# A change to a kernel

A Trainium2 kernel in Tile. Each change is traced through the code before it is run; then its result is given, and at the end why.

## The kernel

This version passes the check below.

~~~python
from contextlib import ExitStack
import concourse.bass as bass
import concourse.tile as tile
from concourse import mybir
from concourse.masks import make_identity
from concourse._compat import with_exitstack
F32 = mybir.dt.float32
I32 = mybir.dt.int32
AF = mybir.ActivationFunctionType
ALU = mybir.AluOpType
AX = mybir.AxisListType
P = 128
D = 256
NQ = 256
NK = 120
NB = 2
NT = NB * NQ // P
TOK = NB * NQ
CTX = NB * NK
H0, D0 = 16, 64
H1, D1 = 16, 16
NC0 = H0 * D0 // P
NE = 8
VW = 2 * D1
EPS = 1e-5
THRESHOLD = 0.1
ALPHA = 1.702
LIMIT = 7.0
@with_exitstack
def kernel_body(
    ctx: ExitStack,
    tc: tile.TileContext,
    x,
    ctxT,
    g,
    wqT0,
    wkT0,
    wvT0,
    woT0,
    bo0,
    gate_w,
    gate_b,
    expert_w,
    expert_b,
    wq1,
    bq1,
    wk1,
    bk1,
    wv1,
    bv1,
    wo1,
    bo1,
    ridx,
    rw,
    gu_w,
    gu_b,
    dn_w,
    dn_b,
    out,
    n_groups,
):
    nc = tc.nc
    PSUM = bass.MemoryType.PSUM
    const = ctx.enter_context(tc.tile_pool(name="const", bufs=1))
    wp = ctx.enter_context(tc.tile_pool(name="weights", bufs=1))
    xp = ctx.enter_context(tc.tile_pool(name="x", bufs=3))
    cp = ctx.enter_context(tc.tile_pool(name="ctx", bufs=3))
    lnp = ctx.enter_context(tc.tile_pool(name="ln", bufs=2))
    xnp = ctx.enter_context(tc.tile_pool(name="xn", bufs=1))
    t4 = ctx.enter_context(tc.tile_pool(name="t4", bufs=4))
    qp = ctx.enter_context(tc.tile_pool(name="q", bufs=2))
    kp = ctx.enter_context(tc.tile_pool(name="k", bufs=2))
    vp = ctx.enter_context(tc.tile_pool(name="v", bufs=2))
    exp_f = ctx.enter_context(tc.tile_pool(name="exp_f", bufs=4))
    exp_b = ctx.enter_context(tc.tile_pool(name="exp_b", bufs=4))
    atp = ctx.enter_context(tc.tile_pool(name="attnT", bufs=6))
    aop = ctx.enter_context(tc.tile_pool(name="ao", bufs=1))
    bdp = ctx.enter_context(tc.tile_pool(name="bd", bufs=2))
    sm = ctx.enter_context(tc.tile_pool(name="small", bufs=4))
    ps_s = ctx.enter_context(tc.tile_pool(name="ps_s", bufs=2, space=PSUM))
    ps_m = ctx.enter_context(tc.tile_pool(name="ps_m", bufs=4, space=PSUM))
    def mm_psum():
        return ps_m.tile([P, 512], F32, tag="mm", name="mm")
    def t_psum():
        return ps_m.tile([P, 512], F32, tag="mm", name="tp")
    xv = x.rearrange("(b p c) d -> p b (c d)", p=P, c=NQ // P)
    ov = out.rearrange("(b p c) d -> p b (c d)", p=P, c=NQ // P)
    ctxv = ctxT.rearrange("(k p) n -> p k n", p=P)
    def load_group(gi):
        xt = xp.tile([P, NT, D], F32, tag="x", name="xt")
        nc.sync.dma_start(
            out=xt.rearrange("p (b c) d -> p b (c d)", b=NB),
            in_=xv[:, gi * NB : (gi + 1) * NB, :],
        )
        ct = cp.tile([P, 2, CTX], F32, tag="ct", name="ct")
        nc.sync.dma_start(out=ct, in_=ctxv[:, :, gi * CTX : (gi + 1) * CTX])
        return xt, ct
    first = load_group(0)
    def weight(ap, name, k):
        n = ap.shape[-1]
        t = wp.tile([P, k, n], F32, tag=name, name=name)
        nc.sync.dma_start(out=t, in_=ap.rearrange("(k p) n -> p k n", p=P))
        return t
    def rows(ap, name):
        n = ap.shape[-1]
        t = const.tile([P, n], F32, tag=name, name=name)
        nc.sync.dma_start(out=t, in_=ap.partition_broadcast(P))
        return t
    def plain(ap, name, dtype=F32):
        t = const.tile(list(ap.shape), dtype, tag=name, name=name)
        nc.sync.dma_start(out=t, in_=ap)
        return t
    ident = const.tile([P, P], F32, tag="ident", name="ident")
    make_identity(nc, ident)
    mhalf = const.tile([P, NT], F32, tag="mhalf", name="mhalf")
    nc.gpsimd.memset(mhalf, -0.5)
    wk0_s = weight(wkT0, "wk0", 2)
    wv0_s = weight(wvT0, "wv0", 2)
    wq0_s = weight(wqT0, "wq0", 2)
    g_s = rows(g, "g")
    bo0_s = rows(bo0, "bo0")
    wo0_s = weight(woT0, "wo0", NC0)
    gw_s = weight(gate_w, "gw", 2)
    gb_s = rows(gate_b, "gb")
    ew_s = wp.tile([P, 2, NE, D], F32, tag="ew", name="ew")
    for k in range(2):
        nc.sync.dma_start(
            out=ew_s[:, k], in_=expert_w[:, k * P : (k + 1) * P, :].rearrange("e p n -> p e n")
        )
    def padded(ap, name):
        t = const.tile([P, ap.shape[-1]], F32, tag=name, name=name)
        nc.gpsimd.memset(t, 0.0)
        nc.sync.dma_start(out=t[: ap.shape[0], :], in_=ap)
        return t
    eb_s = padded(expert_b, "eb")
    wT = const.tile([P, TOK], F32, tag="wT", name="wT")
    nc.gpsimd.memset(wT, 0.0)
    wq1_s = weight(wq1, "wq1", 2)
    wk1_s = weight(wk1, "wk1", 2)
    wv1_s = weight(wv1, "wv1", 2)
    wo1_s = weight(wo1, "wo1", 2)
    bq1_s = plain(bq1, "bq1")
    bk1_s = plain(bk1, "bk1")
    bv1_s = rows(bv1, "bv1")
    bo1_s = rows(bo1, "bo1")
    tg = const.tile([P, 4], F32, tag="tg", name="tg")
    nc.scalar.activation(tg, g_s, AF.Tanh)
    tg_x0, tg_x1, tg_f0, tg_f1 = (tg[:, i : i + 1] for i in range(4))
    nc.vector.tensor_scalar(bo0_s, bo0_s, tg_x0, None, ALU.mult)
    nc.vector.tensor_scalar(bo1_s, bo1_s, tg_x1, None, ALU.mult)
    hmask8 = const.tile([P, 8], F32, tag="hmask8", name="hmask8")
    nc.gpsimd.memset(hmask8, 1.0)
    nc.gpsimd.affine_select(
        out=hmask8, in_=hmask8, compare_op=ALU.is_ge, fill=0.0,
        base=0, pattern=[[-D1, 8]], channel_multiplier=1,
    )
    nc.gpsimd.affine_select(
        out=hmask8, in_=hmask8, compare_op=ALU.is_ge, fill=0.0,
        base=D1 - 1, pattern=[[D1, 8]], channel_multiplier=-1,
    )
    hmask = const.tile([P, 4], F32, tag="hmask", name="hmask")
    nc.gpsimd.tensor_tensor(hmask, hmask8[:, :4], hmask8[:, 4:], ALU.add)
    vsp = []
    for i in range(2):
        t = const.tile([NK, NB, H1 // 2, 2 * VW], F32, tag=f"vsp{i}", name=f"vsp{i}")
        nc.gpsimd.memset(t, 0.0)
        vsp.append(t)
    def layernorm_T(xt):
        st = lnp.tile([P, NT, 6], F32, tag="st", name="st")
        mv = lnp.tile([P, NT, 2], F32, tag="mv", name="mv")
        for t in range(NT):
            nc.vector.bn_stats(out=st[:, t, :], in_=xt[:, t, :])
            nc.vector.bn_aggr(out=mv[:, t, :], in_=st[:, t, :])
        rstd = lnp.tile([P, NT], F32, tag="rstd", name="rstd")
        nc.gpsimd.tensor_scalar(rstd, mv[:, :, 1], EPS, None, ALU.add)
        nc.gpsimd.tensor_tensor(rstd, rstd, mhalf, ALU.pow)
        yield 0.5
        xn = xnp.tile([P, NT, D], F32, tag="xn", name="xn")
        for t in range(NT):
            nc.vector.tensor_scalar(
                xn[:, t, :], xt[:, t, :], mv[:, t, 0:1], rstd[:, t : t + 1],
                ALU.subtract, ALU.mult,
            )
        yield 0.5
        xnT = t4.tile([P, 2, TOK], F32, tag="t4", name="xnT")
        for k in range(2):
            tp = t_psum()
            for t in range(NT):
                nc.tensor.transpose(
                    tp[:, t * P : (t + 1) * P], xn[:, t, k * P : (k + 1) * P], ident
                )
            nc.scalar.copy(xnT[:, k, :], tp)
            yield 0.5
        return xnT
    def softmax(sp, scale, pool):
        sv = sp[:, :, : 4 * NK].rearrange("p j (c n) -> p j c n", n=NK)
        mx = sm.tile([P, 2, 4], F32, tag="mx", name="mx")
        nc.vector.tensor_reduce(mx, sv, AX.X, ALU.max)
        ex = pool.tile([P, 2, 4, NK], F32, tag="ex", name="ex")
        nc.vector.tensor_tensor(
            ex, sv, mx.unsqueeze(3).to_broadcast([P, 2, 4, NK]), ALU.subtract
        )
        nc.scalar.activation(ex, ex, AF.Exp, scale=scale)
        s = sm.tile([P, 2, 4], F32, tag="sum", name="sum")
        nc.vector.tensor_reduce(s, ex, AX.X, ALU.add)
        nc.vector.reciprocal(s, s)
        nc.gpsimd.tensor_tensor(
            ex, ex, s.unsqueeze(3).to_broadcast([P, 2, 4, NK]), ALU.mult
        )
        return ex
    def transposed(exs, c):
        tp = t_psum()
        for j in range(2):
            for t in range(2):
                o = (j * 2 + t) * P
                nc.tensor.transpose(tp[:NK, o : o + P], exs[t][:, j, c, :], ident)
        aT = atp.tile([NK, 2, NQ], F32, tag="aT", name="aT")
        nc.scalar.copy(aT.rearrange("p j n -> p (j n)"), tp[:NK, :])
        return aT
    def project_out(xt, ts, aoT, w, n, gate):
        ps = mm_psum()
        for i in range(2):
            for c in range(n):
                nc.tensor.matmul(
                    ps[:, i * D : (i + 1) * D],
                    lhsT=aoT[:, c, i * P : (i + 1) * P],
                    rhs=w[:, c, :],
                    start=(c == 0),
                    stop=(c == n - 1),
                )
            if n > 2 and i == 0:
                yield 0.43 * n
        xs = xt[:, ts : ts + 2, :].rearrange("p t d -> p (t d)")
        nc.vector.scalar_tensor_tensor(xs, ps, gate, xs, ALU.mult, ALU.add)
        yield 0.43 * n
    def add_bias(xt, gated_bias):
        nc.gpsimd.tensor_tensor(
            xt, xt, gated_bias.unsqueeze(1).to_broadcast([P, NT, D]), ALU.add
        )
    def context0(ct):
        kT = kp.tile([P, NC0, CTX], F32, tag="kT", name="kT", bufs=1)
        for c2 in range(NC0 // 2):
            ps = mm_psum()
            for i in range(2):
                c = c2 * 2 + i
                for k in range(2):
                    nc.tensor.matmul(
                        ps[:, i * CTX : (i + 1) * CTX],
                        lhsT=wk0_s[:, k, c * P : (c + 1) * P],
                        rhs=ct[:, k, :],
                        start=(k == 0),
                        stop=(k == 1),
                    )
            nc.scalar.copy(
                kT[:, c2 * 2 : c2 * 2 + 2, :].rearrange("p c n -> p (c n)"), ps[:, : 2 * CTX]
            )
            yield 1.6
        vs = []
        for b in range(NB):
            v = vp.tile([NK, H0 * D0], F32, tag="v0", name="v0")
            for n in range(2):
                ps = mm_psum()
                for k in range(2):
                    nc.tensor.matmul(
                        ps[:NK, :],
                        lhsT=ct[:, k, b * NK : (b + 1) * NK],
                        rhs=wv0_s[:, k, n * 512 : (n + 1) * 512],
                        start=(k == 0),
                        stop=(k == 1),
                    )
                nc.scalar.copy(v[:, n * 512 : (n + 1) * 512], ps[:NK, :])
                yield 1.7
            vs.append(v)
        return kT, vs
    def attention0(xt, xnT, kT, vs):
        nch = NC0 // 2
        def queries(b, hf):
            qT = qp.tile([P, nch, NQ], F32, tag="qT", name="qT")
            for c2 in range(nch // 2):
                ps = mm_psum()
                for i in range(2):
                    c = hf * nch + c2 * 2 + i
                    for k in range(2):
                        nc.tensor.matmul(
                            ps[:, i * NQ : (i + 1) * NQ],
                            lhsT=wq0_s[:, k, c * P : (c + 1) * P],
                            rhs=xnT[:, k, b * NQ : (b + 1) * NQ],
                            start=(k == 0),
                            stop=(k == 1),
                        )
                nc.scalar.copy(
                    qT[:, c2 * 2 : c2 * 2 + 2, :].rearrange("p c n -> p (c n)"), ps
                )
                yield 1.7
            return qT
        def scores(b, hf, qT):
            exs = []
            for t in range(2):
                sp = ps_s.tile([P, 2, 512], F32, tag="sp", name="sp")
                for ci in range(nch):
                    for j in range(2):
                        r = slice(j * D0, (j + 1) * D0)
                        nc.tensor.matmul(
                            sp[:, j, ci * NK : (ci + 1) * NK],
                            lhsT=qT[r, ci, t * P : (t + 1) * P],
                            rhs=kT[r, hf * nch + ci, b * NK : (b + 1) * NK],
                            start=True,
                            stop=True,
                        )
                exs.append(softmax(sp, D0**-0.5, exp_f))
                yield 0.9
            return exs
        def attend(b, hf, exs, aoT):
            for c2 in range(nch // 2):
                aTs = []
                for i in range(2):
                    aTs.append(transposed(exs, c2 * 2 + i))
                    yield 0.45
                ps = mm_psum()
                for i in range(2):
                    for j in range(2):
                        h = 2 * (hf * nch + c2 * 2 + i) + j
                        nc.tensor.matmul(
                            ps[j * D0 : (j + 1) * D0, i * NQ : (i + 1) * NQ],
                            lhsT=vs[b][:, h * D0 : (h + 1) * D0],
                            rhs=aTs[i][:, j, :],
                            start=True,
                            stop=True,
                        )
                c = hf * nch + c2 * 2
                nc.scalar.copy(
                    aoT[:, c : c + 2, :], ps.rearrange("p (i n) -> p i n", i=2)
                )
                yield 1.2
        def finish(b, hf, exs):
            yield from attend(b, hf, exs, aoT[b])
            if hf == 1:
                yield from project_out(xt, b * 2, aoT[b], wo0_s, NC0, tg_x0)
        add_bias(xt, bo0_s)
        aoT = {}
        before = None
        for b in range(NB):
            aoT[b] = aop.tile([P, NC0, NQ], F32, tag="ao0", name="ao0")
            for hf in range(2):
                qT = yield from queries(b, hf)
                exs = yield from scores(b, hf, qT)
                if before is not None:
                    yield from finish(*before)
                before = (b, hf, exs)
        yield from finish(*before)
    def add_weighted_bias(xt, w, bias):
        tp = t_psum()
        for t in range(NT):
            nc.tensor.transpose(tp[:NE, t * P : (t + 1) * P], w[:, t, :], ident)
        nc.scalar.copy(wT[:NE, :], tp[:NE, :])
        yield 0.5
        for tt in range(NT // 2):
            ps = mm_psum()
            for i in range(2):
                t = tt * 2 + i
                nc.tensor.matmul(
                    ps[:, i * D : (i + 1) * D],
                    lhsT=wT[:, t * P : (t + 1) * P],
                    rhs=bias,
                    start=True,
                    stop=True,
                )
            xs = xt[:, tt * 2 : tt * 2 + 2, :].rearrange("p t d -> p (t d)")
            nc.vector.tensor_tensor(xs, ps, xs, ALU.add)
            yield 0.9
    def ffn0(xt):
        xnT = yield from layernorm_T(xt)
        ps = mm_psum()
        for t in range(NT):
            for k in range(2):
                nc.tensor.matmul(
                    ps[:, t * NE : (t + 1) * NE],
                    lhsT=xnT[:, k, t * P : (t + 1) * P],
                    rhs=gw_s[:, k, :],
                    start=(k == 0),
                    stop=(k == 1),
                )
        full = [P, NT, NE]
        w = sm.tile(full, F32, tag="w", name="w")
        s = sm.tile([P, NT], F32, tag="ws", name="ws")
        z = sm.tile([P, NT], F32, tag="wz", name="wz")
        wide = s.unsqueeze(2).to_broadcast(full)
        nc.vector.tensor_tensor(
            w, ps[:, : NT * NE].rearrange("p (t e) -> p t e", t=NT),
            gb_s.unsqueeze(1).to_broadcast(full), ALU.add,
        )
        nc.vector.tensor_reduce(s, w, AX.X, ALU.max)
        nc.vector.tensor_tensor(w, w, wide, ALU.subtract)
        nc.scalar.activation(w, w, AF.Exp)
        yield 1.8
        nc.vector.tensor_reduce(s, w, AX.X, ALU.add)
        nc.vector.reciprocal(s, s)
        nc.vector.tensor_tensor(w, w, wide, ALU.mult)
        nc.vector.scalar_tensor_tensor(w, w, THRESHOLD, w, ALU.is_ge, ALU.mult)
        nc.vector.tensor_reduce(s, w, AX.X, ALU.add)
        nc.vector.tensor_scalar(z, s, 0.0, None, ALU.is_equal)
        nc.vector.tensor_tensor(s, s, z, ALU.add)
        nc.vector.reciprocal(s, s)
        nc.vector.tensor_tensor(w, w, wide, ALU.mult)
        nc.vector.tensor_scalar(w, w, tg_f0, None, ALU.mult)
        yield 1.0
        for t in range(NT):
            for e2 in range(NE // 2):
                ps = mm_psum()
                for k in range(2):
                    nc.tensor.matmul(
                        ps,
                        lhsT=xnT[:, k, t * P : (t + 1) * P],
                        rhs=ew_s[:, k, e2 * 2 : e2 * 2 + 2, :].rearrange("p e n -> p (e n)"),
                        start=(k == 0),
                        stop=(k == 1),
                    )
                for i in range(2):
                    e = e2 * 2 + i
                    nc.vector.scalar_tensor_tensor(
                        xt[:, t, :], ps[:, i * D : (i + 1) * D], w[:, t, e : e + 1],
                        xt[:, t, :], ALU.mult, ALU.add,
                    )
                yield 1.7
            if t == 0:
                yield from add_weighted_bias(xt, w, eb_s)
    def context1(ct, v):
        ps = mm_psum()
        for m in range(2):
            for k in range(2):
                nc.tensor.matmul(
                    ps[:, m * CTX : (m + 1) * CTX],
                    lhsT=wk1_s[:, k, m * P : (m + 1) * P],
                    rhs=ct[:, k, :],
                    start=(k == 0),
                    stop=(k == 1),
                )
        kT = kp.tile([P, 2, CTX], F32, tag="kT1", name="kT1", bufs=1)
        for m in range(2):
            nc.scalar.activation(
                kT[:, m, :], ps[:, m * CTX : (m + 1) * CTX], AF.Identity,
                bias=bk1_s[:, m : m + 1],
            )
        yield 1.6
        ps = mm_psum()
        for b in range(NB):
            for k in range(2):
                nc.tensor.matmul(
                    ps[:NK, b * D : (b + 1) * D],
                    lhsT=ct[:, k, b * NK : (b + 1) * NK],
                    rhs=wv1_s[:, k, :],
                    start=(k == 0),
                    stop=(k == 1),
                )
        pv = ps[:NK, :].rearrange("p (b r i d) -> p b r i d", b=NB, i=2, d=D1)
        bv = bv1_s[:NK, :].rearrange("p (r i d) -> p r i d", i=2, d=D1)
        for i in range(2):
            for b in range(NB):
                o = i * (VW + D1)
                nc.vector.tensor_tensor(
                    v[:, b, :, o : o + D1], pv[:, b, :, i, :], bv[:, :, i, :], ALU.add
                )
        yield 1.7
        return kT
    def attention1(xt, kT, v):
        xnT = yield from layernorm_T(xt)
        qT = t4.tile([P, 2, TOK], F32, tag="t4", name="qT1")
        for m in range(2):
            ps = mm_psum()
            for k in range(2):
                nc.tensor.matmul(
                    ps,
                    lhsT=wq1_s[:, k, m * P : (m + 1) * P],
                    rhs=xnT[:, k, :],
                    start=(k == 0),
                    stop=(k == 1),
                )
            nc.scalar.activation(qT[:, m, :], ps, AF.Identity, bias=bq1_s[:, m : m + 1])
            yield 1.7
        aoT = t4.tile([P, 2, TOK], F32, tag="t4", name="ao1")
        add_bias(xt, bo1_s)
        def scores(b, m):
            kbd = bdp.tile([P, 4, NK], F32, tag="kbd", name="kbd")
            nc.gpsimd.tensor_tensor(
                kbd,
                kT[:, m, b * NK : (b + 1) * NK].unsqueeze(1).to_broadcast([P, 4, NK]),
                hmask.unsqueeze(2).to_broadcast([P, 4, NK]),
                ALU.mult,
            )
            exs = []
            for t in range(2):
                o = b * NQ + t * P
                sp = ps_s.tile([P, 2, 512], F32, tag="sp", name="sp")
                for j in range(2):
                    r = slice(j * 64, (j + 1) * 64)
                    nc.tensor.matmul(
                        sp[:, j, : 4 * NK],
                        lhsT=qT[r, m, o : o + P],
                        rhs=kbd[r].rearrange("p h n -> p (h n)"),
                        start=True,
                        stop=True,
                    )
                exs.append(softmax(sp, D1**-0.5, exp_b))
                yield 0.8
            return exs
        def attend(b, m, exs):
            aTs = []
            for c in range(4):
                aTs.append(transposed(exs, c))
                yield 0.45
            ps = mm_psum()
            for c in (0, 2, 1, 3):
                for j in range(2):
                    r, i = j * 2 + c // 2, c % 2
                    nc.tensor.matmul(
                        ps[r * VW : (r + 1) * VW, :NQ],
                        lhsT=v[:, b, m * 4 + r, i * VW : (i + 1) * VW],
                        rhs=aTs[c][:, j, :],
                        start=(i == 0),
                        stop=(i == 1),
                    )
            nc.scalar.copy(aoT[:, m, b * NQ : (b + 1) * NQ], ps[:, :NQ])
            yield 1.2
        def finish(b, m, exs):
            yield from attend(b, m, exs)
            if m == 1:
                yield from project_out(
                    xt, b * 2, aoT[:, :, b * NQ : (b + 1) * NQ], wo1_s, 2, tg_x1
                )
        before = None
        for b in range(NB):
            for m in range(2):
                exs = yield from scores(b, m)
                if before is not None:
                    yield from finish(*before)
                before = (b, m, exs)
        yield from finish(*before)
    def ffn1(xt):
        shape = [P, NT, NE]
        idx = sm.tile([P, NT, 2], I32, tag="idx", name="idx", bufs=1)
        rws = sm.tile(shape, F32, tag="rws", name="rws", bufs=1)
        for b in range(NB):
            tb = slice(b * NQ, (b + 1) * NQ)
            nc.sync.dma_start(
                out=idx[:, b * 2 : b * 2 + 2, :], in_=ridx[tb, :].rearrange("(p c) k -> p c k", p=P)
            )
            nc.sync.dma_start(
                out=rws[:, b * 2 : b * 2 + 2, :], in_=rw[tb, :].rearrange("(p c) e -> p c e", p=P)
            )
        gub_s = plain(gu_b, "gub")
        dnb_s = padded(dn_b, "dnb")
        lane_i = sm.tile([P, NE], I32, tag="lane_i", name="lane_i", bufs=1)
        nc.gpsimd.iota(lane_i, pattern=[[1, NE]], base=0, channel_multiplier=0)
        lane = sm.tile([P, NE], F32, tag="lane", name="lane", bufs=1)
        nc.vector.tensor_copy(lane, lane_i)
        idxf = sm.tile([P, NT, 2], F32, tag="idxf", name="idxf", bufs=1)
        nc.vector.tensor_copy(idxf, idx)
        w = sm.tile(shape, F32, tag="w1", name="w1", bufs=1)
        hit = sm.tile(shape, F32, tag="hit", name="hit", bufs=1)
        for k, o in enumerate((w, hit)):
            nc.vector.tensor_tensor(
                o, lane.unsqueeze(1).to_broadcast(shape),
                idxf[:, :, k : k + 1].to_broadcast(shape), ALU.is_equal,
            )
        nc.vector.tensor_tensor(w, w, hit, ALU.add)
        nc.vector.tensor_tensor(w, w, rws, ALU.mult)
        nc.vector.tensor_scalar(w, w, tg_f1, None, ALU.mult)
        xnT = yield from layernorm_T(xt)
        yield from add_weighted_bias(xt, w, dnb_s)
        for e in range(NE):
            gu = exp_b.tile([P, 2, 2, D], F32, tag="ex", name="gu")
            nc.sync.dma_start(out=gu, in_=gu_w[e].rearrange("(k p) s n -> p k s n", p=P))
            dn = cp.tile([P, 2, D], F32, tag="ct", name="dn")
            nc.sync.dma_start(out=dn, in_=dn_w[e].rearrange("(k p) n -> p k n", p=P))
            hT = t4.tile([P, 2, TOK], F32, tag="t4", name="hT")
            for m in range(2):
                pss = []
                for s in range(2):
                    ps = mm_psum()
                    for k in range(2):
                        nc.tensor.matmul(
                            ps,
                            lhsT=gu[:, k, s, m * P : (m + 1) * P],
                            rhs=xnT[:, k, :],
                            start=(k == 0),
                            stop=(k == 1),
                        )
                    pss.append(ps)
                gate = atp.tile([P, TOK], F32, tag="aT", name="gate")
                up = atp.tile([P, TOK], F32, tag="aT", name="up")
                sig = atp.tile([P, TOK], F32, tag="aT", name="sig")
                nc.vector.tensor_scalar(
                    gate, pss[0], gub_s[:, e, 0, m : m + 1], LIMIT, ALU.add, ALU.min
                )
                nc.vector.tensor_scalar(
                    up, pss[1], gub_s[:, e, 1, m : m + 1], LIMIT, ALU.add, ALU.min
                )
                nc.vector.tensor_scalar(up, up, -LIMIT, 1.0, ALU.max, ALU.add)
                nc.scalar.activation(sig, gate, AF.Sigmoid, scale=ALPHA)
                nc.vector.tensor_tensor(gate, gate, sig, ALU.mult)
                nc.vector.tensor_tensor(hT[:, m, :], up, gate, ALU.mult)
                yield 3.4
            for tt in range(NT // 2):
                ps = mm_psum()
                for i in range(2):
                    t = tt * 2 + i
                    for m in range(2):
                        nc.tensor.matmul(
                            ps[:, i * D : (i + 1) * D],
                            lhsT=hT[:, m, t * P : (t + 1) * P],
                            rhs=dn[:, m, :],
                            start=(m == 0),
                            stop=(m == 1),
                        )
                for i in range(2):
                    t = tt * 2 + i
                    nc.vector.scalar_tensor_tensor(
                        xt[:, t, :], ps[:, i * D : (i + 1) * D], w[:, t, e : e + 1],
                        xt[:, t, :], ALU.mult, ALU.add,
                    )
                yield 1.7
    def front(xt, ct):
        xnT = yield from layernorm_T(xt)
        kT, vs = yield from context0(ct)
        yield from attention0(xt, xnT, kT, vs)
    def back(gi, xt, ct):
        kT = yield from context1(ct, vsp[gi % 2])
        yield from ffn0(xt)
        yield from attention1(xt, kT, vsp[gi % 2])
        if gi == 0:
            yield from ffn1(xt)
        nc.sync.dma_start(
            out=ov[:, gi * NB : (gi + 1) * NB, :],
            in_=xt.rearrange("p (b c) d -> p b (c d)", b=NB),
        )
    def together(*stages):
        live = [[0.0, i, g, total] for i, (g, total) in enumerate(stages)]
        while live:
            s = min(live)
            try:
                s[0] += next(s[2]) / s[3]
            except StopIteration:
                live.remove(s)
    FRONT, BACK, FIRST = 66.0, 63.0, 105.0
    loaded = {0: first}
    for gi in range(n_groups + 1):
        stages = []
        if gi + 1 < n_groups:
            loaded[gi + 1] = load_group(gi + 1)
        if gi > 0:
            stages.append((back(gi - 1, *loaded.pop(gi - 1)), FIRST if gi == 1 else BACK))
        if gi < n_groups:
            stages.append((front(*loaded[gi]), FRONT))
        together(*stages)
def _laid_out(i):
    import numpy as np
    c = np.ascontiguousarray
    a = {k: np.asarray(v) for k, v in i.items()}
    def columns(v):
        return c(v.reshape(-1, P).T)
    gu = a["L1_ffn_gate_up_proj"]
    gub = a["L1_ffn_gate_up_proj_bias"]
    return {
        "x": c(a["x"].reshape(-1, D)),
        "ctxT": c(a["ctx_1024"].reshape(-1, D).T),
        "g": np.concatenate([a["g_xattn"], a["g_ffn"]]),
        "wqT0": c(a["L0_xattn_Wq"].T),
        "wkT0": c(a["L0_xattn_Wk"].T),
        "wvT0": c(a["L0_xattn_Wv"].T),
        "woT0": c(a["L0_xattn_Wo"].T),
        "bo0": c(a["L0_xattn_bo"]),
        "gate_w": c(a["L0_ffn_gate_w"]),
        "gate_b": c(a["L0_ffn_gate_b"]),
        "expert_w": c(a["L0_ffn_expert_w"]),
        "expert_b": c(a["L0_ffn_expert_b"]),
        "wq1": c(a["L1_xattn_wq"]),
        "bq1": columns(a["L1_xattn_bq"]),
        "wk1": c(a["L1_xattn_wk"]),
        "bk1": columns(a["L1_xattn_bk"]),
        "wv1": c(a["L1_xattn_wv"]),
        "bv1": c(a["L1_xattn_bv"]),
        "wo1": c(a["L1_xattn_wo"]),
        "bo1": c(a["L1_xattn_bo"]),
        "ridx": c(a["L1_ffn_router_indices"]),
        "rw": c(a["L1_ffn_routing_weights"]),
        "gu_w": c(gu.reshape(NE, D, D, 2).transpose(0, 1, 3, 2)),
        "gu_b": c(gub.reshape(NE, 2, P, 2).transpose(2, 0, 3, 1)),
        "dn_w": c(a["L1_ffn_down_proj"]),
        "dn_b": c(a["L1_ffn_down_proj_bias"]),
    }
def _program(arrays, n_tokens, n_groups):
    import concourse.bacc as bacc
    nc = bacc.Bacc("TRN2", target_bir_lowering=False, num_devices=1)
    args = [
        nc.dram_tensor(f"in_{k}", v.shape, mybir.dt.from_np(v.dtype), kind="ExternalInput").ap()
        for k, v in arrays.items()
    ]
    args.append(nc.dram_tensor("out_x", (n_tokens, D), F32, kind="ExternalOutput").ap())
    with tile.TileContext(nc) as tc:
        kernel_body(tc, *args, n_groups=n_groups)
    return nc
def kernel(**inputs):
    from concourse.bass_utils import run_bass_kernel_spmd
    arrays = _laid_out(inputs)
    n = arrays["x"].shape[0]
    nc = _program(arrays, n, n // TOK)
    r = run_bass_kernel_spmd(nc, [{f"in_{k}": v for k, v in arrays.items()}], core_ids=[0])
    return r.results[0]["out_x"].reshape(n // NQ, NQ, D)
~~~

## The check

Each version is built for the chip and then run in the instruction-level simulator with its race detector on. The run must end, and the outputs must be finite and agree with the reference within bounds. A version can fail by a data race, a semaphore race, a deadlock, NaN or inf, wrong values, a read of memory that it has not written, or a refusal by the build. The simulator fills memory that was never written with NaN and refuses most reads of bytes that still belong to an earlier tile. Tile gives a tile its slot at its first write; tiles of one tag take their slots in the order in which the code first writes them, while other ready work may be reordered; a deadlock over slots is found when the kernel is built. The race detector takes semaphore waits and drains, with what follows from them, as order. Queue order serves between TensorE's matmuls and transposes, except in the row-tile case below; on another engine it does not order a compute instruction's write after an earlier compute instruction's read, whatever the distance. It also counts as data races, when nothing orders them, two engines on one PSUM bank and 32-partition quadrant, reads included; two matmuls from different row tiles of one tiling mode into one bank and quadrant; and two Pool instructions in which different Q7 cores both read or both write the same 16 partitions, the cores being counted from each operand's start partition. A wait on an engine's compute instruction covers its earlier compute instructions. Most reads of SBUF or PSUM bytes last written under another tensor's name are refused, padding included.

## Change 1, to the kernel above

~~~diff
--- before.py
+++ after.py
@@ -22,6 +22,7 @@
 NC0 = H0 * D0 // P
 NE = 8
 VW = 2 * D1
+EW = 32
 EPS = 1e-5
 THRESHOLD = 0.1
 ALPHA = 1.702
@@ -120,21 +121,27 @@
     g_s = rows(g, "g")
     bo0_s = rows(bo0, "bo0")
     wo0_s = weight(woT0, "wo0", NC0)
-    gw_s = weight(gate_w, "gw", 2)
-    gb_s = rows(gate_b, "gb")
+    gw_s = wp.tile([P, 2, EW], F32, tag="gw", name="gw")
+    nc.gpsimd.memset(gw_s, 0.0)
+    nc.sync.dma_start(out=gw_s[:, :, :NE], in_=gate_w.rearrange("(k p) n -> p k n", p=P))
+    gb_s = const.tile([P, 1], F32, tag="gb", name="gb")
+    nc.gpsimd.memset(gb_s, 0.0)
+    for t in range(NT):
+        nc.sync.dma_start(out=gb_s[t * EW : t * EW + NE, :], in_=gate_b)
     ew_s = wp.tile([P, 2, NE, D], F32, tag="ew", name="ew")
     for k in range(2):
         nc.sync.dma_start(
             out=ew_s[:, k], in_=expert_w[:, k * P : (k + 1) * P, :].rearrange("e p n -> p e n")
         )
-    def padded(ap, name):
-        t = const.tile([P, ap.shape[-1]], F32, tag=name, name=name)
+    def strips(ap, name):
+        t = const.tile([P, 2, D], F32, tag=name, name=name)
         nc.gpsimd.memset(t, 0.0)
-        nc.sync.dma_start(out=t[: ap.shape[0], :], in_=ap)
-        return t
-    eb_s = padded(expert_b, "eb")
-    wT = const.tile([P, TOK], F32, tag="wT", name="wT")
-    nc.gpsimd.memset(wT, 0.0)
+        for i in range(NT):
+            nc.sync.dma_start(out=t[i * EW : i * EW + NE, i % 2, :], in_=ap)
+        return t.rearrange("p i d -> p (i d)")
+    eb_s = strips(expert_b, "eb")
+    w_s = const.tile([P, NT, EW], F32, tag="w_s", name="w_s")
+    nc.gpsimd.memset(w_s, 0.0)
     wq1_s = weight(wq1, "wq1", 2)
     wk1_s = weight(wk1, "wk1", 2)
     wv1_s = weight(wv1, "wv1", 2)
@@ -350,47 +357,43 @@
         yield from finish(*before)
     def add_weighted_bias(xt, w, bias):
         tp = t_psum()
-        for t in range(NT):
-            nc.tensor.transpose(tp[:NE, t * P : (t + 1) * P], w[:, t, :], ident)
-        nc.scalar.copy(wT[:NE, :], tp[:NE, :])
-        yield 0.5
-        for tt in range(NT // 2):
-            ps = mm_psum()
-            for i in range(2):
-                t = tt * 2 + i
-                nc.tensor.matmul(
-                    ps[:, i * D : (i + 1) * D],
-                    lhsT=wT[:, t * P : (t + 1) * P],
-                    rhs=bias,
-                    start=True,
-                    stop=True,
-                )
-            xs = xt[:, tt * 2 : tt * 2 + 2, :].rearrange("p t d -> p (t d)")
-            nc.vector.tensor_tensor(xs, ps, xs, ALU.add)
-            yield 0.9
+        nc.tensor.transpose(tp[:, :P], w.rearrange("p t e -> p (t e)"), ident)
+        wT = lnp.tile([P, P], F32, tag="wT", name="wT")
+        nc.scalar.copy(wT, tp[:, :P])
+        yield 0.2
+        pss = [mm_psum() for _ in range(2)]
+        for h in range(2):
+            r = slice(h * 2 * EW, (h + 1) * 2 * EW)
+            nc.tensor.matmul(pss[h], lhsT=wT[r, :], rhs=bias[r, :], start=True, stop=True)
+        for h in range(2):
+            xs = xt[:, h * 2 : h * 2 + 2, :].rearrange("p t d -> p (t d)")
+            nc.vector.tensor_tensor(xs, pss[h], xs, ALU.add)
+        yield 1.2
     def ffn0(xt):
         xnT = yield from layernorm_T(xt)
         ps = mm_psum()
-        for t in range(NT):
-            for k in range(2):
+        for k in range(2):
+            for t in range(NT):
                 nc.tensor.matmul(
-                    ps[:, t * NE : (t + 1) * NE],
-                    lhsT=xnT[:, k, t * P : (t + 1) * P],
-                    rhs=gw_s[:, k, :],
+                    ps[t * EW : (t + 1) * EW, :P],
+                    lhsT=gw_s[:, k, :],
+                    rhs=xnT[:, k, t * P : (t + 1) * P],
                     start=(k == 0),
                     stop=(k == 1),
                 )
+        lg = lnp.tile([P, P], F32, tag="lg", name="lg")
+        nc.scalar.activation(lg, ps[:, :P], AF.Identity, bias=gb_s)
+        yield 0.6
+        tp = t_psum()
+        nc.tensor.transpose(tp[:, :P], lg, ident)
+        logits = tp[:, :P].rearrange("p (t e) -> p t e", t=NT)[:, :, :NE]
         full = [P, NT, NE]
-        w = sm.tile(full, F32, tag="w", name="w")
+        w = w_s[:, :, :NE]
         s = sm.tile([P, NT], F32, tag="ws", name="ws")
         z = sm.tile([P, NT], F32, tag="wz", name="wz")
         wide = s.unsqueeze(2).to_broadcast(full)
-        nc.vector.tensor_tensor(
-            w, ps[:, : NT * NE].rearrange("p (t e) -> p t e", t=NT),
-            gb_s.unsqueeze(1).to_broadcast(full), ALU.add,
-        )
-        nc.vector.tensor_reduce(s, w, AX.X, ALU.max)
-        nc.vector.tensor_tensor(w, w, wide, ALU.subtract)
+        nc.vector.tensor_reduce(s, logits, AX.X, ALU.max)
+        nc.vector.tensor_tensor(w, logits, wide, ALU.subtract)
         nc.scalar.activation(w, w, AF.Exp)
         yield 1.8
         nc.vector.tensor_reduce(s, w, AX.X, ALU.add)
@@ -423,7 +426,7 @@
                     )
                 yield 1.7
             if t == 0:
-                yield from add_weighted_bias(xt, w, eb_s)
+                yield from add_weighted_bias(xt, w_s, eb_s)
     def context1(ct, v):
         ps = mm_psum()
         for m in range(2):
@@ -548,14 +551,16 @@
                 out=rws[:, b * 2 : b * 2 + 2, :], in_=rw[tb, :].rearrange("(p c) e -> p c e", p=P)
             )
         gub_s = plain(gu_b, "gub")
-        dnb_s = padded(dn_b, "dnb")
+        dnb_s = strips(dn_b, "dnb")
         lane_i = sm.tile([P, NE], I32, tag="lane_i", name="lane_i", bufs=1)
         nc.gpsimd.iota(lane_i, pattern=[[1, NE]], base=0, channel_multiplier=0)
         lane = sm.tile([P, NE], F32, tag="lane", name="lane", bufs=1)
         nc.vector.tensor_copy(lane, lane_i)
         idxf = sm.tile([P, NT, 2], F32, tag="idxf", name="idxf", bufs=1)
         nc.vector.tensor_copy(idxf, idx)
-        w = sm.tile(shape, F32, tag="w1", name="w1", bufs=1)
+        w_r = sm.tile([P, NT, EW], F32, tag="w1", name="w1", bufs=1)
+        nc.gpsimd.memset(w_r, 0.0)
+        w = w_r[:, :, :NE]
         hit = sm.tile(shape, F32, tag="hit", name="hit", bufs=1)
         for k, o in enumerate((w, hit)):
             nc.vector.tensor_tensor(
@@ -566,7 +571,7 @@
         nc.vector.tensor_tensor(w, w, rws, ALU.mult)
         nc.vector.tensor_scalar(w, w, tg_f1, None, ALU.mult)
         xnT = yield from layernorm_T(xt)
-        yield from add_weighted_bias(xt, w, dnb_s)
+        yield from add_weighted_bias(xt, w_r, dnb_s)
         for e in range(NE):
             gu = exp_b.tile([P, 2, 2, D], F32, tag="ex", name="gu")
             nc.sync.dma_start(out=gu, in_=gu_w[e].rearrange("(k p) s n -> p k s n", p=P))
~~~

### Trace

1. Hunks.
- `EW = 32`; `NT * EW = 4 * 32 = 128 = P`.
- `gw_s` becomes `[P, 2, 32]`, zeroed, columns 0:8 loaded. `gb_s` becomes `[P, 1]`, zeroed, four DMAs into partitions `t*32 : t*32+8`.
- `strips` replaces `padded`: `[P, 2, 256]`, zeroed, four DMAs. Const `wT` goes; const `w_s` `[P, 4, 32]` comes, zeroed.
- `add_weighted_bias`: one transpose, `wT` in `lnp`, two `mm` tiles, two K=64 matmuls.
- `ffn0`: gate matmuls with swapped operands into partition strips of one `mm` tile, `lg` in `lnp`, a transpose, `logits` read from PSUM, `w` a view of `w_s`.
- The call passes `w_s`.
- `ffn1`: `strips(dn_b)`, `w_r` `[P, 4, 32]` zeroed, the call passes `w_r`.
- `_laid_out` is unchanged.

2. `gw_s` load. Source `gate_w` is `[256, 8]`, rearranged to `[128, 2, 8]`; destination `gw_s[:, :, :NE]` is `[128, 2, 8]`. The memset writes all 32 columns of both `k` first and the DMA overwrites part of the same tile, which Tile orders as write after write. Columns 8:32 hold zero when the matmul reads them.

3. `gb_s` load. The line is `nc.sync.dma_start(out=gb_s[t * EW : t * EW + NE, :], in_=gate_b)`. The destination is `[8, 1]`: partitions 0:8, 32:40, 64:72, 96:104. What is the shape of `gate_b`? `_laid_out` still gives `"gate_b": c(a["L0_ffn_gate_b"])` with no reshape. The passing code read it through `rows`, which allocates `[P, ap.shape[-1]]` and fills it from `ap.partition_broadcast(P)`, as it does for `g`, a one-dimensional concatenation. It then used `gb_s.unsqueeze(1).to_broadcast([P, NT, NE])`, so the last dimension is 8. The source is therefore a row of 8, `[8]` on this reading, set against a column `[8, 1]`. The element counts agree (8 and 8); the ranks differ (1 and 2). The other `dma_start` calls pair sides of equal shape: `plain` allocates `list(ap.shape)`, and the per-partition biases `bq1`, `bk1` are laid out on the host by `columns`. Whether `dma_start` accepts unequal shapes with equal counts is decided in lines that are left out, and the Trainium skill does not say. If accepted, element e lands on partition `32t + e`, which is what step 5 needs. This stays an open risk of refusal, not a shown fault.

4. `strips`. Source `[8, 256]`, destination `t[i*32 : i*32+8, i % 2, :]` is `[8, 256]`. Strip 0 goes to half 0 at partitions 0:8, strip 1 to half 1 at 32:40, strip 2 to half 0 at 64:72, strip 3 to half 1 at 96:104. The rest is zero from the memset. Tags `eb` and `dnb` are each allocated once, since `ffn1` runs only for `gi == 0`.

5. Gate matmuls. `lhsT=gw_s[:, k, :]` is K=128, M=32; `rhs` is `[128, 128]`; the output `ps[t*32:(t+1)*32, :128]` starts at 0, 32, 64, 96. The order is k=0 for t=0..3 with `start`, then k=1 for t=0..3. Does a later `start` clear an open group's written-bits? The Trainium skill, "PSUM — Partial Sum Buffer", states that the first matmul of a group clears the bank only on the quadrants it writes, and that groups in different quadrants are independent. With M=32 each t owns one quadrant: t=1's start clears 32:64 only, t=3's clears 96:128 only, and at k=1 each finds its bits set and adds. All eight use the full 128 rows, so they are column tiles of one row tile and queue order serves. All 128 partitions by 128 columns are written before `activation(lg, ps[:, :P], ..., bias=gb_s)`. Rows 8:32 of each strip come out 0 + 0.

6. Logits. `lg[32t+e, p]` transposes to `tp[p, 32t+e]`, the logit of token `(p, t)` for expert e. `logits` takes e < 8. Both readers, `tensor_reduce` and `tensor_tensor(w, logits, wide, subtract)`, are on VectorE with one PSUM input, and both precede the `yield 1.8`. Neighbours on ScalarE: Identity is in every table set, and Exp follows. The padded zeros do not enter the max.

7. `w_s` across groups. Only columns 0:8 of each strip are written, so 8:32 stay zero. One `back` is live at a time, so group g+1's subtract is written in the code after group g's last scalar read `w[:, t, e:e+1]` and after its transpose. Tile tracks the write after read on the one tile. The scalar slice is `[P, 1]` at column `32t + e`, aligned fp32.

8. Weighted bias. `wT[32t+e, p] = w[p, t, e]`, a full `[128, 128]` write from `tp[:, :P]`. For h=0, rows 0:64: `out[p, (i d)] = sum over q of wT[q, p] * bias[q, i, d]`. Half 0 is nonzero only at q 0:8 (t=0) and half 1 only at q 32:40 (t=1). For h=1, rows 64:128 give t=2 in half 0 and t=3 in half 1. This matches `xt[:, h*2:h*2+2, :]`. Both operands start at partition 0 or 64, and N=512 fills one bank. The two matmuls are from different row tiles: could they share a bank? `pss = [mm_psum() for _ in range(2)]` makes two tiles. Even if the second took the first's slot, it would come only after the release that follows the VectorE add; live together, they have separate banks.

9. Slots of tag `mm`, 4 bufs. Gate `ps` is read by `lg` before `yield 0.6`. In `add_weighted_bias`, `tp` is read before `yield 0.2`, and `pss` are written and read with no yield between. At most two new tiles are held together. The front's `project_out` holds one `ps` across `yield 0.43 * n`, which makes three of four, so no reader sits behind a blocked write. `wT` and `lg` have 2 bufs each and are consumed by the next TensorE step of their own stage.

10. `w_r`. It has `bufs=1` and one allocation, is zeroed by a full-partition GpSimd memset from partition 0, then written by VectorE through the view. `is_equal`, add and mult match `[P, 4, 8]`.

11. SBUF per partition. Added: `gw` +192 B, `eb` +1024, `dnb` +1024, `w_s` +512, `wT` 2×512, `lg` 2×512, `w1` +384, total 5184 B. Removed: const `wT` 2048, tag `w` 4×128 = 512, `gb` at most 28, about 2560 B. Net growth is about 2.6 KiB. PSUM stays at 4 + 4 banks. The usable limit of the builder is not printed, so a refusal for space cannot be excluded, but nothing shows one.

12. Weighing. The arithmetic, the written-bits, the banks and the slots all close on printed lines. Two risks of refusal remain open and unshown: the rank mismatch in the `gate_b` DMA (step 3), the larger one, and space (step 11). The riskiest new on-chip access is the pair of row-tiled bias matmuls, closed by `pss = [mm_psum() for _ in range(2)]`. Next come the interleaved gate groups, closed by `ps[t * EW : (t + 1) * EW, :P]` with `EW = 32`. The forecast is a pass, with a build refusal as the likeliest alternative.

Verdict before the run: it passes the check (chance of passing: 60 in 100).

### Result

The version passed the check. It also gave the right result on a Trainium2 chip.

## Why change 1 passed

A near version failed with a data race:

~~~text
PsumBankConflict: PSUM bank conflict (core 0): PE WRITE(mm_820) and the earlier PE WRITE(mm_820) both use PSUM bank 6, partitions 0-31, and nothing orders them: the earlier instruction is PE instruction #317 and engine PE is only synchronized with PE instructions through #316. PSUM collision: two Tensor Engine matmuls from different row tiles (stationary operands at SBUF partitions 0 and 32, tiling mode 32x128) write the same PSUM bank quadrant (partitions 0-127 and 0-127) without ordering. The PE array runs different row tiles of one tiling mode concurrently; on trn2 this is NRT error 1004 (PSUM_COLLISION) at 4 or more fp32 columns per matmul and silently wrong sums at 1-2 columns.
[cut]
~~~

From that version to this one:

~~~diff
--- before.py
+++ after.py
@@ -135,9 +135,9 @@
         )
     def strips(ap, name):
-        t = const.tile([P, ap.shape[-1]], F32, tag=name, name=name)
+        t = const.tile([P, 2, D], F32, tag=name, name=name)
         nc.gpsimd.memset(t, 0.0)
-        for o in range(0, P, EW):
-            nc.sync.dma_start(out=t[o : o + ap.shape[0], :], in_=ap)
-        return t
+        for i in range(NT):
+            nc.sync.dma_start(out=t[i * EW : i * EW + NE, i % 2, :], in_=ap)
+        return t.rearrange("p i d -> p (i d)")
     eb_s = strips(expert_b, "eb")
     w_s = const.tile([P, NT, EW], F32, tag="w_s", name="w_s")
@@ -363,12 +363,7 @@
         yield 0.2
         pss = [mm_psum() for _ in range(2)]
-        for i in range(2):
-            for h in range(2):
-                t = h * 2 + i
-                r = slice(t * EW, (t + 1) * EW)
-                nc.tensor.matmul(
-                    pss[h][:, i * D : (i + 1) * D], lhsT=wT[r, :], rhs=bias[r, :],
-                    start=True, stop=True,
-                )
+        for h in range(2):
+            r = slice(h * 2 * EW, (h + 1) * 2 * EW)
+            nc.tensor.matmul(pss[h], lhsT=wT[r, :], rhs=bias[r, :], start=True, stop=True)
         for h in range(2):
             xs = xt[:, h * 2 : h * 2 + 2, :].rearrange("p t d -> p (t d)")
~~~

The riskiest place is the row-tiled bias matmul in `add_weighted_bias`. The Trainium skill, "PSUM — Partial Sum Buffer", states that matmuls from different row tiles must not write one bank and quadrant together; the message gives the same rule.

The near version issued four K=32 matmuls, t = 0, 2, 1, 3. Those for t=0 (rows 0:32) and t=1 (rows 32:64) wrote `pss[0][:, 0:256]` and `pss[0][:, 256:512]`: disjoint columns, one bank, all 128 partitions. That matches the message: both writes name `mm_820`, bank 6, stationary operands at partitions 0 and 32. t=2 and t=3 shared `pss[1]` likewise. With 256 columns per matmul, message and skill both give error 1004 on trn2 (not run on a chip).

This version issues one K=64 matmul per tile: `nc.tensor.matmul(pss[h], lhsT=wT[r, :], rhs=bias[r, :], start=True, stop=True)`. Rows 0:64 write `pss[0]`, rows 64:128 write `pss[1]`, so each bank has one writer. The merge is exact because `strips` loads `t[i * EW : i * EW + NE, i % 2, :]` into a zeroed tile: column half 0 sees only the even strip, half 1 only the odd one.

The kernel before the change also wrote two column halves of one `ps`, but with the full 128-row `wT` as `lhsT`, a single row tile, where queue order serves.

The trace in hindsight. Step 8 decided it: it checked the `i % 2` layout and gave each row tile its own `mm` tile. Step 5 closed the interleaved gate groups by quadrant. The sums of step 11 recount to 5184 B added and 2560 to 2588 B removed.

Step 3 inferred the shape of `gate_b` and rested on left-out lines of `dma_start`; step 11 lacked the builder's space limit. The pass settles both: the load into `gb_s[t * EW : t * EW + NE, :]` was accepted and gave right values, and the tiles fit. It also bears out the slot count of step 9.

To carry over. When a change splits a matmul's contraction into partition strips, list for each PSUM tile the start partitions of the `lhsT` operands that write it. Two different row tiles of one tiling mode writing one bank and quadrant without a wait or an explicit drain between them collide even on disjoint columns.
